# A change to a kernel

A Trainium2 kernel in raw Bass. Each change is traced through the code before it is run; then its result is given, and at the end why.

## The inputs

From the reference program:

~~~python
kernel_name = 'mk_xattn_ffn_d2_seqx_r4_8f49d8'
~~~

The reference program's inputs, by name, type and shape:

~~~text
x: float32 [8, 256, 256]
ctx_768: float32 [8, 256, 192]
mask_BxS_bf1: bool [8, 256]
mask_BxS2_bf1: bool [8, 256]
L0_xattn_Wq: float32 [256, 128]
L0_xattn_Wk: float32 [192, 128]
L0_xattn_Wv: float32 [192, 256]
L0_xattn_W_film_in: float32 [256, 512]
L0_xattn_b_film_in: float32 [512]
L0_xattn_W_film_out: float32 [256, 512]
L0_xattn_b_film_out: float32 [512]
L0_xattn_g_norm_in: float32 [256]
L0_xattn_b_norm_in: float32 [256]
L0_xattn_g_norm_out: float32 [256]
L0_xattn_b_norm_out: float32 [256]
L0_xattn_g_ffn: float32 [256]
L0_xattn_b_ffn: float32 [256]
L0_xattn_W1: float32 [256, 1024]
L0_xattn_b1: float32 [1024]
L0_xattn_W2: float32 [1024, 256]
L0_xattn_b2: float32 [256]
L0_xattn_log_dt: float32 [256]
L0_xattn_A_re: float32 [256, 64]
L0_xattn_A_im: float32 [256, 64]
L0_xattn_C_re: float32 [256, 64]
L0_xattn_C_im: float32 [256, 64]
L0_xattn_D_skip: float32 [256]
L0_xattn_mod_gate: float32 []
L0_ffn_q_nw: float32 [255, 256]
L0_ffn_q_nb: float32 [255]
L0_ffn_q_w1: float32 [256, 256, 16]
L0_ffn_q_b1: float32 [256, 16]
L0_ffn_q_w2: float32 [256, 16, 256]
L0_ffn_q_b2: float32 [256, 256]
L0_ffn_k_nw: float32 [255, 256]
L0_ffn_k_nb: float32 [255]
L0_ffn_k_w1: float32 [256, 256, 16]
L0_ffn_k_b1: float32 [256, 16]
L0_ffn_k_w2: float32 [256, 16, 256]
L0_ffn_k_b2: float32 [256, 256]
L0_ffn_v_nw: float32 [255, 256]
L0_ffn_v_nb: float32 [255]
L0_ffn_v_w1: float32 [256, 256, 16]
L0_ffn_v_b1: float32 [256, 16]
L0_ffn_v_w2: float32 [256, 16, 256]
L0_ffn_v_b2: float32 [256, 256]
L0_ffn_f_nw: float32 [255, 256]
L0_ffn_f_nb: float32 [255]
L0_ffn_f_w1: float32 [256, 256, 16]
L0_ffn_f_b1: float32 [256, 16]
L0_ffn_f_w2: float32 [256, 16, 256]
L0_ffn_f_b2: float32 [256, 256]
L1_xattn_wq: float32 [256, 256]
L1_xattn_bq: float32 [256]
L1_xattn_wk: float32 [192, 256]
L1_xattn_bk: float32 [256]
L1_xattn_wv: float32 [192, 256]
L1_xattn_bv: float32 [256]
L1_xattn_wo: float32 [256, 256]
L1_xattn_bo: float32 [256]
L1_ffn_router_w: float32 [256, 8]
L1_ffn_router_bias: float32 []
L1_ffn_gate_w: float32 [8, 256, 128]
L1_ffn_up_w: float32 [8, 256, 128]
L1_ffn_down_w: float32 [8, 128, 256]
L1_ffn_s_gate_w: float32 [256, 512]
L1_ffn_s_up_w: float32 [256, 512]
L1_ffn_s_down_w: float32 [512, 256]
~~~

## The kernel

This version passes the check below. Parts that the changes do not touch are left out, as marked.

~~~python
from contextlib import ExitStack
import numpy as np
import concourse.bass as bass
from concourse import mybir
ALU = mybir.AluOpType
ACT = mybir.ActivationFunctionType
AX_X = mybir.AxisListType.X
F32 = mybir.dt.float32
BF16 = mybir.dt.bfloat16
I32 = mybir.dt.int32
U8 = mybir.dt.uint8
P = 128
B = 8
S = 256
D = 256
DCTX = 192
CP = DCTX // 2
ST = S // P
DC = D // P
NT = B * ST
# ... lines 21 to 24 left out
NA, NCP = 32, 8
# ... lines 26 to 28 left out
NN, NL, LW, DEPTH = 255, 256, 16, 8
# ... lines 30 to 34 left out
ROUND = 12582912.0
# ... lines 36 to 42 left out
GH = GL * LW
# ... lines 44 to 47 left out
    def __init__(self, handle, per=1):
        self.s = handle
        self.per = per
# ... lines 51 to 71 left out
class Chain:
    def __init__(self, eng, handle, turn=0, per=0):
        self.eng, self.s, self.base, self.per, self.n = eng, handle, turn * per, per, 0
    def mark(self, ins):
        self.n += 1
        ins.then_inc(self.s, 1)
        return self.n
    def wait(self, n=None):
        self.eng.wait_ge(self.s, self.base + (self.n if n is None else n))
# ... lines 81 to 87 left out
class Core:
    def __init__(self, nc, ctx, dram):
        self.nc, self.ctx, self.dram, self.own = nc, ctx, dram, []
        self.x = self.sb(ctx, "x_tokens", [P, NT, D])
        self.ctxT = self.sb(ctx, "ctx_T", [CP, 2, B * S])
        self.ident = self.sb(ctx, "identity", [P, P])
        self.ones_bf = self.sb(ctx, "ones_row_bf16", [P, P], BF16)
        self.minus_half = self.sb(ctx, "minus_half", [P, ST])
# ... lines 96 to 104 stand in the diff
        self.back = self.sb(ctx, "sorted_places", [P, 3, NT], I32)
    def sb(self, ctx, name, shape, dt=F32, side="left"):
        return ctx.enter_context(self.nc.sbuf_tensor(name, shape, dt, side=side))
    def shared(self, ctx, name, *parts):
# ... lines 109 to 111 left out
        for part, n in zip(parts, sizes):
            at = 0
# ... lines 114 to 122 left out
    def ps(self, ctx, name, shape, dt=F32):
        return ctx.enter_context(self.nc.psum_tensor(name, shape, dt))
    def sem(self, name):
        handle = self.nc.alloc_semaphore(name=name)
        self.own.append(handle)
        return handle
# ... lines 129 to 131 left out
        self.own = []
# ... lines 133 to 148 left out
        def sb(name, shape, dt=F32):
            return core.sb(ctx, "a_" + name, shape, dt)
# ... lines 151 to 197 left out
def first_stage(core, ctx, kr, ki, weights, leaves, tokens):
    nc, dram = core.nc, core.dram
    R = H0 * ST
    HALF = R // 2
    HD = D // 2
    with ExitStack() as own:
        def sb(name, shape, dt=F32):
            return core.sb(own, name, shape, dt)
# ... lines 206 to 221 left out
        zr, pair = shared("s4_Z_re_a_pair", [[NCP, HD]], [[HALF, S]])
# ... lines 223 to 234 left out
        neg_mask, half = sb("a_neg_mask", [P, 1]), sb("a_minus_half", [P, ST])
# ... lines 236 to 243 left out
        xnT, qk, score = sb("a_xnT", [P, DC, S]), sb("a_qk", [P, 2, S]), sb("a_score", [P, R, S])
# ... lines 245 to 272 left out
        y_sb, y_ps, xt_pre, xt_sb = sig("a_y"), sig("a_y_ps"), sig("a_xt_pre"), sig("a_xt")
        h_var, h_rs, h_sb = sig("a_h_var"), sig("a_h_rstd"), sig("a_h")
# ... lines 275 to 1080 left out
    def __init__(self, core, ctx):
        self.mv = core.sb(ctx, "token_mean_var", [P, NT, 2])
        self.factor = core.sb(ctx, "token_factor", [P, NT])
class Norms:
    def __init__(self, core, ctx, name, kinds, tiles=ST, lasting=False):
        self.core, self.kinds, self.tiles = core, kinds, tiles
        self.st = core.sb(ctx, name + "_stats", [P, tiles, 6])
        self.mv = core.sb(ctx, name + "_mean_var", [P, kinds, tiles, 2])
        self.rstd = core.sb(ctx, name + "_rstd", [P, kinds, tiles])
        self.half = core.sb(ctx, name + "_minus_half", [P, tiles])
        sem = core.lasting_sem if lasting else core.sem
        self.var = Signal(sem(name + "_var"), kinds)
        self.rs = Signal(sem(name + "_rs"), kinds)
# ... lines 1094 to 1111 left out
GROUP = 8
# ... lines 1113 to 1115 left out
WORD = 23
# ... lines 1117 to 1128 stand in the diff
    def __init__(self, core, ctx):
        self.path = core.sb(ctx, "leaf_path", [P, 2, NL], BF16)
        self.table = core.sb(ctx, "leaf_table", [P, 2, NG8 + 1], BF16)
        self.tri = core.sb(ctx, "earlier_rows", [P, P], BF16)
        self.unit_leaf = core.sb(ctx, "unit_leaf", [P, NG8])
        self.group_no = core.sb(ctx, "group_no", [P, NG8])
        self.row_no = core.sb(ctx, "row_no", [P, 2])
        self.token_no = core.sb(ctx, "token_no", [P, NT])
        self.offset = core.sb(ctx, "bias_row_offset", [P, 4])
        self.margin = core.sb(ctx, "minus_margin", [P, 1])
        self.ints = core.sb(ctx, "leaf_ints", [P, 2 + 4 + NT + 2 * NG8], I32)
        self.power = core.sb(ctx, "word_powers", [P, WORDS], I32)
        self.bit = core.sb(ctx, "word_bits", [P, WORDS])
# ... lines 1142 to 1162 left out
        do(pool.affine_select(out=self.tri[:], in_=self.tri[:], compare_op=ALU.is_gt, fill=0.0,
                              base=0, pattern=[[1, P]], channel_multiplier=-1))
# ... lines 1165 to 1169 left out
        do(pool.affine_select(out=here, in_=here, compare_op=ALU.is_ge, fill=0.0, base=0,
                              pattern=[[-WORD, WORDS]], channel_multiplier=1))
        do(pool.affine_select(out=here, in_=here, compare_op=ALU.is_ge, fill=0.0, base=WORD - 1,
                              pattern=[[WORD, WORDS]], channel_multiplier=-1))
        n = 0
        for width, step, base, by_row in ((2, P, 0, 1), (4, NL, 0, 0), (NT, P, 0, 1),
                                          (NG8, 1, 0, 0), (NG8, P, 0, 1)):
# ... lines 1177 to 1195 left out
class GroupWeights:
    def __init__(self, core, ctx):
        self.w1 = core.sb(ctx, "leaf_w1", [P, DC, NG8 * P])
        self.w2 = core.sb(ctx, "leaf_w2", [P, NG8 * D])
        self.b1 = core.sb(ctx, "leaf_b1", [P, 4, NG8])
        self.rows = core.dram["group_w"]
        self.pair_in = [core.lasting_sem(f"leaf_pair_in{n}") for n in range(PAIRS8)]
        self.b1_in = core.lasting_sem("leaf_b1_in")
        self.loads = 0
    PAIR = 3 * 16
    def load_pair(self, sp, f, pair):
        at = (f * PAIRS8 + pair) * P
        rows = self.rows[at:at + P]
# ... lines 1209 to 1213 left out
    def load_biases(self, sp):
        for f in range(4):
            at = f * PAIRS8 * P
            rows = self.rows[at:at + PAIRS8 * P, DC * GH:DC * GH + 2]
            sp.dma_start(self.b1[:, f, :].rearrange("p (g c) -> p g c", c=2),
                         rows.rearrange("(g p) c -> p g c", p=P)).then_inc(self.b1_in, 16)
class Places:
    def __init__(self, core, ctx, nf):
        self.groups = core.sb(ctx, f"groups{nf}", [P, nf, NT, NG8], BF16)
        self.earlier = core.sb(ctx, f"earlier_groups{nf}", [P, nf, NT + 1, NG8], BF16)
# ... lines 1224 to 1232 stand in the diff
        self.st, self.hold = sb("stats", [P, NT - NEXT * ST, 6]), sb("hold", [P, ST])
        self.side = [sb(f"side{n}", [P, 2, S], BF16) for n in range(2)]
        self.leaf = [sb(f"leaf{n}", [P, 2, S], BF16) for n in range(2)]
        psX, psL, psS = banks
        self.psT = psX[0][:].rearrange("p (c s) -> p c s", c=DC)
        self.psG = psX[1][:, 0:ST * (NG8 + 1)].rearrange("p (t g) -> p t g", t=ST)
        self.psL, self.psS = ([b[:].rearrange("p (c s) -> p c s", c=2) for b in part]
# ... lines 1240 to 1249 stand in the diff
    def sync(self, sp):
        dram = self.core.dram
        for n, f in enumerate("qkv"):
            sp.dma_start(self.nw[:, n, :, :], dram[f"L0_ffn_{f}_nwT"]
                         .rearrange("(c p) n -> p c n", p=P)).then_inc(self.loaded[n], 16)
# ... lines 1255 to 1260 stand in the diff
            q = slice(b * ST, (b + 1) * ST)
            wait_apart(pool, self.var, b - NEXT + 1)
            standard_factors(self.core, pool, do, self.tokens.factor[:, q], self.hold[:],
                             self.tokens.mv[:, q, 1]).then_inc(self.rs, 1)
# ... lines 1265 to 1280 left out
    def dve_first(self, dve, do):
# ... lines 1282 to 1287 left out
        for t in range(NEXT * ST, NT):
            last = dve.bn_aggr(mv[:, t, :], self.st[:, t - NEXT * ST, :])
            if t % ST == ST - 1:
# ... lines 1291 to 1297 stand in the diff
            dve.wait_ge(self.rs, b - NEXT + 1)
# ... lines 1299 to 1319 left out
    def dve_take(self, dve, do, n):
# ... lines 1321 to 1323 left out
        at = slice(b * ST, (b + 1) * ST)
        do.mark(dve.tensor_copy(groups[:, f, at, :], self.psG[:, :, 0:NG8]))
        dve.tensor_copy(self.rows[:, at, leaf_at(f)], self.psG[:, :, NG8]).then_inc(self.G_sb, 1)
        for t in range(b * ST, (b + 1) * ST):
            do.wait()
            last = dve.tensor_tensor(earlier[:, f, t + 1, :], earlier[:, f, t, :],
                                     groups[:, f, t, :], ALU.add)
            if t < NT - 1:
# ... lines 1332 to 1344 stand in the diff
            pe.wait_ge(self.T_sb, b)
# ... lines 1346 to 1382 left out
class LastBiases:
    def __init__(self, core, leaf_i, weights):
        self.core, self.leaf_i, self.weights = core, leaf_i, weights
        self.added = core.lasting_sem("last_biases_added")
# ... lines 1387 to 1394 left out
            self.add(pool, b)
# ... lines 1396 to 1404 stand in the diff
            return core.sb(own, f"{name}_{n}", shape, dt)
        run = [sb(f"start{n}", [P, NG8 // 2 + NG8]) for n in range(2)]
        reach, below = sb("reach", [P, NG8]), sb("below", [P, 2, NG8])
# ... lines 1408 to 1424 stand in the diff
                                          [[B, DC, S], [NT, NG8]])
            ys = [y0, y1]
        else:
            ys, xnT, at = [sb("y", [P, NT * D])], None, sb("at", [P, NT, NG8])
# ... lines 1429 to 1433 left out
        psZ = core.ps(own, f"{name}_psZ", [P, 512])
        counted, count_in, ranked, steps_at, words_ps, words_in = (
# ... lines 1436 to 1451 stand in the diff
        def no(f, u):
# ... lines 1453 to 1466 left out
        def next_group(eng, found, f, u, group):
            if u == 0:
                return 0
            at = u - 1
# ... lines 1471 to 1475 left out
            return eng.snap(here, min_val=max(0, u - NT + 1), max_val=min(u, NG8 - 1))
# ... lines 1477 to 1494 stand in the diff
                        pool.wait_ge(stored[t], 16 * (f - 1))
                    pool.indirect_dma_start(
# ... lines 1497 to 1540 stand in the diff
                                 ys[f % 2][:, t * D:(t + 1) * D]).then_inc(stored[t], 16)
                def pair(f, j):
                    sp.wait_ge(y_ps, no(f - 1, min(2 * j + NT + 1, UNITS)))
                    weights.load_pair(sp, first + f, j)
                if route:
                    route.sync(sp)
# ... lines 1547 to 1564 stand in the diff
                                j += 1
                            store(f, t)
# ... lines 1567 to 1577 left out
            def _(act):
# ... lines 1579 to 1608 left out
                found = [read_words(act, 0)]
# ... lines 1610 to 1626 left out
            @block.vector
# ... lines 1628 to 1634 stand in the diff
                        dve.wait_ge(counted, f + 1)
                        dve.tensor_copy(run[0][:, LOW + 1:], psZ[:, 0:NG8 - 1]
                                        ).then_inc(count_in, 1)
                        dve.wait_ge(count_in, f + 1)
# ... lines 1639 to 1643 left out
                def steps(f, k):
# ... lines 1645 to 1659 left out
                def slots(f, k):
                    if k == 0:
                        dve.wait_ge(ranked, f + 1)
                        ranks = psZ if f else psY[0]
                        do(dve.tensor_tensor(at[:], ranks[:].rearrange("p (t g) -> p t g", g=NG8),
                                             run[1][:, LOW:].unsqueeze(1)
# ... lines 1666 to 1674 stand in the diff
                def pack(f):
                    dve.wait_ge(words_ps, f + 1)
                    dve.tensor_copy(words[0:1, :, f], (psZ if f else psX[0])[0:1, 0:WORDS]
                                    ).then_inc(words_in, 1)
# ... lines 1679 to 1737 stand in the diff
                    if n >= 2:
                        dve.wait_ge(y_ps, n - 1)
                    dve.scalar_tensor_tensor(hT[n % 2][:], xT[:, DC, bass.ds(g * -P + u * P, P)],
                                             leaves.unit_leaf[:, bass.ds(g, 1)], act_h[n % 2][:],
                                             ALU.is_equal, ALU.mult).then_inc(h_sb, 1)
# ... lines 1743 to 1746 left out
                def add(f, u, g):
# ... lines 1748 to 1756 left out
                    dve.tensor_tensor(here, psY[n % 3][:, 0:D], here, ALU.add).then_inc(y_sb, 1)
                for r in run:
# ... lines 1759 to 1764 stand in the diff
                        if i < route.ITEMS:
                            route.dve_sides(dve, i)
# ... lines 1767 to 1772 left out
                        if i == B + 5:
                            slots(0, 0)
# ... lines 1775 to 1784 stand in the diff
                        if i == 2 * B + 4:
                            starts(1, 1)
                        if i == 2 * B + 6:
                            slots(1, 0)
# ... lines 1789 to 1813 stand in the diff
                for n, (f, u) in enumerate(order):
                    now = g
                    read_later(dve, found, f, u)
                    if n + 1 < len(order):
                        g = next_group(dve, found, *order[n + 1], now)
# ... lines 1819 to 1834 stand in the diff
                    for c in range(DC):
# ... lines 1836 to 1843 stand in the diff
                    pe.wait_ge(x_sb, f * NT + tile_needed(u) + 1)
                    pe.wait_ge(w_sb, n + 1)
                    if n >= 2:
                        pe.wait_ge(h_act, n - 1)
# ... lines 1848 to 1852 left out
                def output(f, u, g):
                    n = no(f, u)
                    pe.wait_ge(h_sb, n + 1)
                    if n >= 3:
                        pe.wait_ge(y_sb, n - 2)
                    pe.matmul(psY[n % 3][:, 0:D], hT[n % 2][:], weights.w2[:, bass.ds(g * D, D)],
                              start=True, stop=True).then_inc(y_ps, 1)
# ... lines 1860 to 1867 stand in the diff
                              start=True, stop=True).then_inc(counted, 1)
                def rank(f):
                    if f:
                        pe.wait_ge(count_in, f + 1)
# ... lines 1872 to 1874 left out
                    pe.matmul(out[:], core.ones_bf[:],
                              places.earlier[:, f, 0:NT, :].rearrange("p t g -> p (t g)"),
                              start=False, stop=True).then_inc(ranked, 1)
# ... lines 1878 to 1884 stand in the diff
                    for w in range(WORDS):
# ... lines 1886 to 1911 stand in the diff
                    for i in range(route.ITEMS + 2):
# ... lines 1913 to 1918 left out
                        if i >= 2:
                            route.pe_look_up(pe, i - 2)
                        if i == B + 3:
# ... lines 1922 to 1927 stand in the diff
                        if i == 2 * B + 5:
                            rank(1)
# ... lines 1930 to 1936 stand in the diff
                    pe.wait_ge(slots_in, 1)
                    pe.wait_ge(route.G_sb, route.ITEMS)
                    pe.wait_ge(route.leaf_sb, route.ITEMS)
                    pe.wait_ge(route.side_sb, route.ITEMS)
# ... lines 1941 to 1959 left out
def token_attention(core, leaves, weights, places, rows, leaf_i):
    nc, dram = core.nc, core.dram
    MASKED, SLOTS4 = 127, 4
    with ExitStack() as own:
        def sb(n, shape, dt=F32):
            return core.sb(own, "t_" + n, shape, dt)
        nw, nb = sb("nw", [P, DC, NN]), sb("nb", [P, 2])
# ... lines 1967 to 1987 left out
        mchain, ychain, cchain = (core.sem("t_dve_" + n) for n in ("max", "y", "count"))
        PART = ST * 16
        with nc.Block() as block:
            @block.sync
# ... lines 1992 to 2001 stand in the diff
# ... lines 2002 to 2011 left out
            def _(pool):
# ... lines 2013 to 2224 left out
QC = H1 // 4
HALVES = 2
SUM_ROW = DH1
# ... lines 2228 to 2232 left out
    def __init__(self, core, ctx):
        self.dram = core.dram
        def sb(n, shape):
            return core.sb(ctx, "c_" + n, shape, side="right")
        wq, wk = sb("wq", [P, DC, QC * P]), sb("wk", [CP, 2, QC * P])
        wv, wo = sb("wv", [CP, 2, D]), sb("wo", [P, DC, D])
        bq, bk = sb("bq", [P, QC]), sb("bk", [P, QC])
        bv, bo = sb("bv", [P, D]), sb("bo", [P, D])
        self.buffers = wq, wk, wv, wo, bq, bk, bv, bo
        self.loaded = core.lasting_sem("c_loaded")
# ... lines 2243 to 2257 left out
def second_attention(core, weights, last, ahead, moe_front):
    nc, dram = core.nc, core.dram
    QK_SLOTS = 3
    with ExitStack() as own:
        def sb(n, shape, dt=F32):
            return core.sb(own, "c_" + n, shape, dt)
        wq, wk, wv, wo, bq, bk, bv, bo = weights.buffers
        loaded, N_LOADS = weights.loaded, weights.LOADS
        xn, xnT = sb("xn", [P, ST, D]), sb("xnT", [P, DC, S])
# ... lines 2267 to 2276 left out
        ready, blank = core.sem("c_ready"), core.sem("c_blank")
# ... lines 2278 to 2280 left out
        bias_in, norm, done = (sig("c_" + n) for n in ("bias_in", "norm", "done"))
# ... lines 2282 to 2715 left out
NU = NH + NE
class MoeWeights:
    LOADS = 13
    def __init__(self, core, ctx):
        self.dram = core.dram
        def sb(n, shape, dt=F32):
            return core.sb(ctx, "m_" + n, shape, dt)
        gate, up = sb("gate", [P, NU, DC, P]), sb("up", [P, NU, DC, P])
        down = sb("down", [P, NU, D])
        router = sb("router", [P, DC, NE])
        bias = sb("router_bias", [P, 1])
        lower = sb("lower", [P, NE, NE])
        self.buffers = gate, up, down, router, bias, lower
        self.loaded = core.lasting_sem("m_loaded")
# ... lines 2730 to 2747 left out
    def __init__(self, core, ctx):
        def flag(n):
            return Signal(core.lasting_sem("m_" + n))
        self.core = core
        self.xn = core.sb(ctx, "m_xn", [P, MT, D])
        self.xnT = core.sb(ctx, "m_xnT", [P, DC, MS])
        self.norms = Norms(core, ctx, "m", 1, MT, lasting=True)
        self.norm, self.t_ps, self.t_sb = (flag(n) for n in ("norm", "t_ps", "t_sb"))
        self.ready, self.nchain, self.pchain = (core.lasting_sem("m_" + n) for n in (
            "ready", "dve_norm", "pool"))
# ... lines 2758 to 2760 left out
        do = Chain(dve, self.nchain, b, MT)
# ... lines 2762 to 2770 left out
        do = Chain(pool, self.pchain, i, 1)
# ... lines 2772 to 2782 left out
        def sb(n, shape, dt=F32):
            return core.sb(own, "m_" + n, shape, dt)
        gate, up, down, router, bias, lower = weights.buffers
        loaded, N_LOADS = weights.loaded, weights.LOADS
        xnT = front.xnT
# ... lines 2788 to 2799 left out
        norm, t_ps, t_sb = front.norm, front.t_ps, front.t_sb
        r_ps, cen, exps, weights, shared, out_sb = (
            sig("m_" + n) for n in ("r_ps", "centred", "exps", "weights", "shared", "out_sb"))
        g_ps, g_sb, a_sb, d_ps = (sig("m_" + n, NU) for n in ("g_ps", "g_sb", "a_sb", "d_ps"))
# ... lines 2804 to 2971 left out
def program(nc, dram):
    with ExitStack() as ctx:
        core = Core(nc, ctx, dram)
        leaf_i = core.sb(ctx, "leaf_rows", [P, NT, 4], I32)
        with ExitStack() as tables:
            leaves = Leaves(core, tables)
            tokens = TokenFactors(core, tables)
# ... lines 2979 to 2983 left out
            with ExitStack() as ffn:
                weights = GroupWeights(core, ffn)
                rows = core.sb(ffn, "token_rows", [P, NT, XW])
# ... lines 2987 to 2993 stand in the diff
                last = LastBiases(core, leaf_i, second)
# ... lines 2995 to 3052 left out
def kernel(**inputs):
# ... lines 3054 to 3061 left out
    for name, a in arrays.items():
        feed[f"in_{name}"] = a
        dram[name] = nc.dram_tensor(f"in_{name}", a.shape, _mybir.dt.from_np(a.dtype),
                                    kind="ExternalInput").ap()
    dram["out"] = nc.dram_tensor("out_0", _OUT_SHAPE, F32, kind="ExternalOutput").ap()
# ... lines 3067 to 3069 left out
~~~

## The check

Each version is built for the chip and then run in the instruction-level simulator with its race detector on. The run must end, and the outputs must be finite and agree with the reference within bounds. A version can fail by a data race, a semaphore race, a deadlock, NaN or inf, wrong values, a read of memory that it has not written, or a refusal by the build. The simulator fills memory that was never written with NaN and refuses most reads of bytes that still belong to an earlier tile.

## Change 1, to the kernel above

~~~diff
--- before.py
+++ after.py
@@ -96,9 +96,8 @@
         self.plus_half = self.sb(ctx, "plus_half", [P, ST])
         self.loads = [self.sem("x_loaded"), self.sem("ctx_loaded")]
         self.setup = self.sem("constants_set")
-        self.sorted_x = [nc.dram_tensor(f"sorted_x_{'qkvf'[f]}", (NT * P, width(f)), F32, kind="Internal").ap()
-                         for f in range(3)]
-        self.rows_f = nc.dram_tensor("rows_f", (NT * P, D + 1), F32, kind="Internal").ap()
+        self.rows_x, self.rows_f = (nc.dram_tensor(n, (NT * P, D), F32, kind="Internal").ap()
+                                    for n in ("rows_x", "rows_f"))
         self.rows_out = self.lasting_sem("rows_f_out")
         self.sorted_y = [nc.dram_tensor(f"sorted_y_{f}", (NT * P, D), F32, kind="Internal").ap()
                          for f in "qkvf"]
@@ -1117,12 +1116,9 @@
 WORDS = 2
 assert UNITS - 1 <= WORD * WORDS
 EXPONENT, FRACTION_BITS = 127, 23
-TOKEN = D + 1
 XW = D + 4
 def leaf_at(f):
-    return (D, D + 2, D + 3, D)[f]
-def width(f):
-    return (D + 2, D + 3, XW, D + 2)[f]
+    return D + f
 RIGHT = 0.5
 MARGIN = DEPTH * RIGHT - 1.0
 class Leaves:
@@ -1224,9 +1220,9 @@
 class Routing:
     NF = 3
     ITEMS = B + 2 * B
-    def __init__(self, core, ctx, tokens, leaves, places, rows, leaf_i, nw, xnT, banks):
+    def __init__(self, core, ctx, tokens, leaves, places, rows, nw, xnT, banks):
         self.core, self.tokens, self.leaves = core, tokens, leaves
-        self.places, self.rows, self.leaf_i, self.nw, self.xnT = places, rows, leaf_i, nw, xnT
+        self.places, self.rows, self.nw, self.xnT = places, rows, nw, xnT
         def sb(n, shape, dt=F32):
             return core.sb(ctx, "r_" + n, shape, dt)
         self.nb = sb("nb", [P, self.NF, 2])
@@ -1240,10 +1236,10 @@
                               for part in (psL, psS))
         self.loaded = [core.sem(f"r_loaded{f}") for f in range(self.NF)]
         (self.ready, self.var, self.rs, self.norm, self.T_ps, self.T_sb, self.L_ps, self.side_sb,
-         self.S_ps, self.leaf_sb, self.G_ps, self.G_sb, self.routed, self.leaves_known) = (
+         self.S_ps, self.leaf_sb, self.G_ps, self.G_sb, self.routed, self.rows_out) = (
             core.sem("r_" + n) for n in ("ready", "var", "factor_out", "norm", "T_ps", "T_sb", "L_ps",
                                          "side_sb", "S_ps", "leaf_sb", "G_ps", "G_sb", "routed",
-                                         "leaves_known"))
+                                         "rows_out"))
     MASKED = 127
     def item(self, n):
         return n % B, n // B
@@ -1255,6 +1251,10 @@
             nbs = dram[f"L0_ffn_{f}_nb"].rearrange("(n a) -> n a", a=1)
             sp.dma_start(self.nb[:, n, 0:1], nbs[0:P]).then_inc(self.loaded[n], 16)
             sp.dma_start(self.nb[0:self.MASKED, n, 1:2], nbs[P:NN]).then_inc(self.loaded[n], 16)
+    def store(self, sp, b):
+        sp.wait_ge(self.norm, b + 1)
+        sp.dma_start(self.core.rows_x[b * S:(b + 1) * S, :].rearrange("(t p) d -> p t d", p=P),
+                     self.rows[:, b * ST:(b + 1) * ST, 0:D]).then_inc(self.rows_out, 16)
     def pool(self, pool):
         do = Chain(pool, self.core.sem("r_pool"))
         for b in range(NEXT, B):
@@ -1291,7 +1291,6 @@
                 last.then_inc(self.var, 1)
         self.leaves.convert(dve, do)
         do(dve.memset(self.places.earlier[:, :, 0, :], 0.0))
-        do(dve.tensor_copy(self.rows[:, :, TOKEN], self.leaves.token_no[:]))
     def dve_normal(self, dve, b):
         if b >= NEXT:
             dve.wait_ge(self.var, b - NEXT + 1)
@@ -1332,13 +1331,6 @@
                 do.mark(last)
             else:
                 last.then_inc(self.routed, 1)
-    def dve_leaves(self, dve):
-        dve.wait_ge(self.G_sb, self.ITEMS)
-        for f in range(self.NF):
-            last = dve.tensor_tensor(
-                self.leaf_i[:, :, f], self.rows[:, :, leaf_at(f)],
-                self.leaves.offset[:, f:f + 1].to_broadcast([P, NT]), ALU.add)
-        last.then_inc(self.leaves_known, 1)
     def pe_turn(self, pe, b):
         pe.wait_ge(self.norm, b + 1)
         if b:
@@ -1396,9 +1388,9 @@
     def sync_ahead(self, sp):
         self.weights.load(sp)
 def group_products(core, name, first, nf, leaves, weights, places, rows, beside, gelu=False,
-                   tokens=None, leaf_i=None):
+                   tokens=None):
     nc = core.nc
-    RING, EARLY = 6 if nf > 1 else NT, 3
+    RING = 6 if nf > 1 else NT
     HALF_K = 0.5 * (P - 1)
     with ExitStack() as own:
         def sb(n, shape, dt=F32):
@@ -1408,17 +1400,15 @@
         passed, step = sb("passed", [P, 2]), sb("step", [P, nf])
         words = sb("words", [1, WORDS, nf], I32)
         slot = sb("slot", [P, nf, NT])
-        token_i = sb("token_i", [P, NT], I32) if nf == 1 else None
-        leaf_row = sb("row_leaf", [P, nf, NT], I32)
-        xs = [sb(f"x{n}", [P, XW]) for n in range(RING)]
-        if nf == 1:
-            column_i, column = sb("column_i", [P, P], I32), sb("column", [P, P])
-            tile_row, tile_no = sb("tile_row", [P, 2, NT]), sb("tile_no", [P, NT])
-            is_row = sb("is_row", [P, NT, P], BF16)
-            is_tile, tile_id, row_id = (sb(n, [P, NT, NT], BF16) for n in (
-                "is_tile", "tile_id", "row_id"))
-            numbered, found_ps, column_in = (core.sem(f"{name}_{n}") for n in (
-                "numbered", "found_ps", "column_in"))
+        token_i, leaf_row = (sb(n, [P, nf, NT], I32) for n in ("token_i", "row_leaf"))
+        sorted_leaf = sb("sorted_leaf", [P, nf, NT])
+        xs = [sb(f"x{n}", [P, D]) for n in range(RING)]
+        column_i, column = sb("column_i", [P, P], I32), sb("column", [P, P])
+        tile_row, tile_no = sb("tile_row", [P, 2, NT]), sb("tile_no", [P, NT])
+        is_row, is_tile = sb("is_row", [P, NT, P], BF16), sb("is_tile", [P, NT, NT], BF16)
+        ids = sb("ids", [P, NT, 3, NT], BF16)
+        numbered, found_ps, found_in, column_in = (core.sem(f"{name}_{n}") for n in (
+            "numbered", "found_ps", "found_in", "column_in"))
         xT, nw = core.shared(own, f"{name}_xT", [[DC + 1, NT * P]], [[3, DC, NN]])
         if nf > 1:
             y0, y1, xnT, at = core.shared(own, f"{name}_y", [[NT * D], [NT * D]],
@@ -1436,16 +1426,15 @@
             core.sem(f"{name}_{n}") for n in ("counted", "count_in", "ranked", "steps_at", "words_ps",
                                               "words_in"))
         slots_in, chain = core.sem(name + "_slots_in"), core.sem(name + "_steps")
-        placed = [core.sem(f"{name}_placed{f}") for f in range(nf)]
         tile_in = [core.sem(f"{name}_tile_in{n}") for n in range(RING)]
         stored, seeded = ([core.sem(f"{name}_{w}{t}") for t in range(NT)] for w in (
             "stored", "seeded"))
-        x_ps, x_sb, w_sb, h_ps, h_act, h_sb, y_ps, y_sb, blank, token_in = (
+        x_ps, x_sb, w_sb, h_ps, h_act, h_sb, y_ps, y_sb, blank = (
             core.sem(f"{name}_{n}") for n in ("x_ps", "x_sb", "w_sb", "h_ps", "h_act", "h_sb",
-                                              "y_ps", "y_sb", "blank", "token_in"))
+                                              "y_ps", "y_sb", "blank"))
         route = None
         if tokens:
-            route = Routing(core, own, tokens, leaves, places, rows, leaf_i, nw, xnT,
+            route = Routing(core, own, tokens, leaves, places, rows, nw, xnT,
                             (psX, psH, psY[1:3]))
         pair_base = weights.loads
         weights.loads += nf
@@ -1477,18 +1466,17 @@
         with nc.Block() as block:
             @block.gpsimd
             def _(pool):
-                def place(f):
-                    pool.wait_ge(slots_in, f + 1)
-                    if route:
-                        pool.wait_ge(route.norm, B)
-                        pool.wait_ge(route.G_sb, (f + 1) * B)
-                    for t in range(NT):
-                        pool.indirect_dma_start(
-                            core.sorted_x[first + f],
-                            bass.IndirectOffsetOnAxis(core.back[:, f, t:t + 1], 0),
-                            rows[:, t, 0:width(first + f)], None).then_inc(placed[f], 16)
+                def gather(f, t):
+                    n = f * NT + t
+                    if t == 0:
+                        pool.wait_ge(found_in, f + 1)
+                    if n >= RING:
+                        pool.wait_ge(x_ps, n - RING + 1)
+                    pool.indirect_dma_start(
+                        xs[n % RING][:], None, core.rows_x if route else core.rows_f,
+                        bass.IndirectOffsetOnAxis(token_i[:, f, t:t + 1], 0)
+                        ).then_inc(tile_in[n % RING], 16)
                 def seed(f, t):
-                    pool.wait_ge(token_in, f * NT + t + 1)
                     if f == 1:
                         pool.wait_ge(slots_in, nf)
                     if f > 1:
@@ -1497,44 +1485,30 @@
                         ys[f % 2][:, t * D:(t + 1) * D], None, core.dram["group_b2"],
                         bass.IndirectOffsetOnAxis(leaf_row[:, f, t:t + 1], 0)
                         ).then_inc(seeded[t], 16)
-                def gather():
-                    pool.iota(column_i[:], pattern=[[1, P]], base=0, channel_multiplier=0
-                              ).then_inc(column_in, 1)
-                    pool.wait_ge(core.rows_out, 16 * B)
-                    pool.wait_ge(token_in, NT)
-                    for t in range(NT):
-                        pool.indirect_dma_start(
-                            xs[t][:, 0:D + 1], None, core.rows_f,
-                            bass.IndirectOffsetOnAxis(token_i[:, t:t + 1], 0)
-                            ).then_inc(tile_in[t], 16)
+                pool.iota(column_i[:], pattern=[[1, P]], base=0, channel_multiplier=0
+                          ).then_inc(column_in, 1)
                 if route:
                     route.pool(pool)
-                    place(0)
-                    pool.wait_ge(route.G_sb, route.ITEMS)
-                    for t in range(NT):
-                        seed(0, t)
-                    for f in range(1, nf):
-                        place(f)
-                    for f in range(1, nf):
-                        for t in range(NT):
+                    pool.wait_ge(route.rows_out, 16 * B)
+                    for f in range(nf):
+                        for t in range(RING):
+                            gather(f, t)
+                        if f == 0:
+                            pool.wait_ge(route.G_sb, route.ITEMS)
+                        for t in range(RING):
+                            seed(f, t)
+                        for t in range(RING, NT):
+                            gather(f, t)
                             seed(f, t)
                 else:
-                    gather()
+                    pool.wait_ge(core.rows_out, 16 * B)
+                    for t in range(NT):
+                        gather(0, t)
                     for t in range(NT):
                         pool.wait_ge(tile_in[t], 16)
                     beside.pool_ahead(pool)
             @block.sync
             def _(sp):
-                def tile(f, t):
-                    n = f * NT + t
-                    if t == 0:
-                        sp.wait_ge(placed[f], 16 * NT)
-                    if n >= RING:
-                        sp.wait_ge(x_ps, n - RING + 1)
-                        sp.wait_ge(token_in, n - RING + 1)
-                    sp.dma_start(xs[n % RING][:, 0:width(first + f)],
-                                 core.sorted_x[first + f][t * P:(t + 1) * P, :]
-                                 ).then_inc(tile_in[n % RING], 16)
                 def store(f, t):
                     sp.wait_ge(y_sb, no(f, last_unit(t)) + 1)
                     sp.dma_start(core.sorted_y[first + f][t * P:(t + 1) * P, :],
@@ -1547,18 +1521,11 @@
                     weights.load_biases(sp)
                     for j in range(PAIRS8):
                         weights.load_pair(sp, first, j)
-                    for t in range(RING):
-                        tile(0, t)
+                        if j % 2:
+                            route.store(sp, j // 2)
                 for f in range(nf):
-                    if route:
-                        for t in range(RING, NT):
-                            tile(f, t)
                     if f + 1 < nf:
-                        for j in range(EARLY):
-                            pair(f + 1, j)
-                        for t in range(RING):
-                            tile(f + 1, t)
-                        j = EARLY
+                        j = 0
                         for t in range(NT):
                             while j < PAIRS8 and 2 * j + NT + 1 <= last_unit(t) + 1:
                                 pair(f + 1, j)
@@ -1628,7 +1595,6 @@
             def _(dve):
                 do = Chain(dve, chain)
                 LOW = NG8 // 2
-                AHEAD, SOON = 5, (38, 30)
                 here = at[:].rearrange("p t g -> p (t g)")
                 def starts(f, k):
                     if k == 0:
@@ -1666,9 +1632,6 @@
                                              .to_broadcast([P, NT, NG8]), ALU.add))
                         do(dve.tensor_tensor(here, here, places.groups[:, f]
                                              .rearrange("p t g -> p (t g)"), ALU.mult))
-                    elif nf == 1:
-                        do(dve.tensor_reduce(slot[:, f, :], at[:], AX_X, ALU.add))
-                        do(dve.tensor_copy(core.back[:, f, :], slot[:, f, :]))
                     else:
                         do(dve.tensor_reduce(slot[:, f, :], at[:], AX_X, ALU.add))
                         dve.tensor_copy(core.back[:, f, :], slot[:, f, :]).then_inc(slots_in, 1)
@@ -1679,59 +1642,76 @@
                 def rank_later(f, u):
                     if f or nf == 1:
                         return
+                    if u == 1:
+                        steps(1, 0)
+                    if u == 2:
+                        steps(1, 1)
                     if u == 3:
+                        found_tokens(1)
+                    if u == 6:
                         pack(1)
-                    if u == 6:
+                    if u == 9:
                         starts(2, 0)
-                    if u == 7:
+                    if u == 10:
                         starts(2, 1)
-                    if u == 8:
+                    if u == 13:
+                        slots(2, 0)
+                    if u == 14:
+                        slots(2, 1)
+                    if u == 15:
+                        locate(2, 0)
+                    if u == 16:
+                        locate(2, 1)
+                    if u == 18:
                         steps(2, 0)
-                    if u == 9:
+                    if u == 19:
                         steps(2, 1)
-                    if u == 11:
-                        slots(2, 0)
-                    if u == 12:
-                        slots(2, 1)
-                    if u == 17:
+                    if u == 20:
+                        found_tokens(2)
+                    if u == 24:
                         pack(2)
                 def number_tokens():
                     dve.wait_ge(column_in, 1)
                     do.mark(dve.tensor_copy(column[:], column_i[:]))
                     do(dve.tensor_scalar(tile_no[:], leaves.token_no[:], leaves.row_no[:, 0:1],
                                          None, ALU.subtract))
-                def locate():
+                def locate(f, k):
                     tile, place = tile_row[:, 0], tile_row[:, 1]
-                    do(dve.tensor_scalar(tile, slot[:, 0, :], -HALF_K, 1.0 / P, ALU.add, ALU.mult))
-                    do(dve.tensor_scalar(tile, tile, ROUND, ROUND, ALU.add, ALU.subtract))
-                    do.mark(dve.scalar_tensor_tensor(place, tile, -float(P), slot[:, 0, :],
-                                                     ALU.mult, ALU.add))
-                    do(dve.tensor_tensor(is_tile[:], tile.unsqueeze(2).to_broadcast([P, NT, NT]),
-                                         column[:, 0:NT].unsqueeze(1).to_broadcast([P, NT, NT]),
-                                         ALU.is_equal))
-                    do.mark(dve.tensor_tensor(tile_id[:], is_tile[:],
-                                              tile_no[:].unsqueeze(2).to_broadcast([P, NT, NT]),
-                                              ALU.mult))
-                    do(dve.tensor_scalar(row_id[:], is_tile[:], leaves.row_no[:, 0:1], None,
-                                         ALU.mult))
-                    half = NT // 2
-                    for n in range(2):
-                        q = slice(n * half, (n + 1) * half)
-                        dve.tensor_tensor(is_row[:, q],
-                                          place[:, q].unsqueeze(2).to_broadcast([P, half, P]),
-                                          column[:].unsqueeze(1).to_broadcast([P, half, P]),
-                                          ALU.is_equal).then_inc(numbered, 1)
-                    dve.wait_ge(found_ps, 1)
-                    dve.tensor_copy(token_i[:], psZ[:, 0:NT]).then_inc(token_in, NT)
-                def token(f, t):
-                    if nf == 1:
-                        return
-                    n = f * NT + t
-                    dve.wait_ge(tile_in[n % RING], 16 * (n // RING + 1))
-                    at = leaf_at(first + f)
-                    dve.tensor_tensor(leaf_row[:, f, t:t + 1], xs[n % RING][:, at:at + 1],
-                                      leaves.offset[:, first + f:first + f + 1], ALU.add
-                                      ).then_inc(token_in, 1)
+                    if k == 0:
+                        do(dve.tensor_scalar(tile, slot[:, f, :], -HALF_K, 1.0 / P, ALU.add,
+                                             ALU.mult))
+                        do(dve.tensor_scalar(tile, tile, ROUND, ROUND, ALU.add, ALU.subtract))
+                        do.mark(dve.scalar_tensor_tensor(place, tile, -float(P), slot[:, f, :],
+                                                         ALU.mult, ALU.add))
+                        do(dve.tensor_tensor(is_tile[:],
+                                             tile.unsqueeze(2).to_broadcast([P, NT, NT]),
+                                             column[:, 0:NT].unsqueeze(1).to_broadcast([P, NT, NT]),
+                                             ALU.is_equal))
+                        for n, value in enumerate((tile_no[:], rows[:, :, leaf_at(first + f)])):
+                            do.mark(dve.tensor_tensor(
+                                ids[:, :, 2 * n], is_tile[:],
+                                value.unsqueeze(2).to_broadcast([P, NT, NT]), ALU.mult))
+                        do(dve.tensor_scalar(ids[:, :, 1], is_tile[:], leaves.row_no[:, 0:1], None,
+                                             ALU.mult))
+                    else:
+                        half = NT // 2
+                        for n in range(2):
+                            q = slice(n * half, (n + 1) * half)
+                            dve.tensor_tensor(is_row[:, q],
+                                              place[:, q].unsqueeze(2).to_broadcast([P, half, P]),
+                                              column[:].unsqueeze(1).to_broadcast([P, half, P]),
+                                              ALU.is_equal).then_inc(numbered, 1)
+                def found_tokens(f):
+                    dve.wait_ge(found_ps, f + 1)
+                    found = psZ[:, 0:3 * NT].rearrange("p (k t) -> p k t", k=3)
+                    do.mark(dve.tensor_copy(sorted_leaf[:, f], found[:, 2]))
+                    do(dve.tensor_copy(tile_row[:, 0], found[:, 0]))
+                    do.mark(dve.tensor_tensor(token_i[:, f], tile_row[:, 0], found[:, 1], ALU.add))
+                    do.mark(dve.tensor_tensor(
+                        leaf_row[:, f], sorted_leaf[:, f],
+                        leaves.offset[:, first + f:first + f + 1].to_broadcast([P, NT]), ALU.add))
+                    do.wait()
+                    dve.tensor_copy(tile_row[:, 1, 0:1], tile_row[:, 0, 0:1]).then_inc(found_in, 1)
                 def leaf_only(f, u, g):
                     n = no(f, u)
                     dve.wait_ge(h_act, n + 1)
@@ -1759,6 +1739,7 @@
                     do(dve.memset(r[:], 0.0))
                 if route:
                     route.dve_first(dve, do)
+                    number_tokens()
                     for i in range(route.ITEMS + 2):
                         if i + 2 < B:
                             route.dve_normal(dve, i + 2)
@@ -1775,10 +1756,16 @@
                         if i == B + 6:
                             slots(0, 1)
                         if i == B + 7:
+                            locate(0, 0)
+                        if i == B + 8:
+                            locate(0, 1)
+                        if i == B + 9:
                             steps(0, 0)
-                        if i == B + 8:
+                        if i == B + 10:
+                            found_tokens(0)
+                        if i == B + 11:
                             steps(0, 1)
-                        if i == B + 11:
+                        if i == 2 * B:
                             pack(0)
                         if i == 2 * B + 3:
                             starts(1, 0)
@@ -1789,25 +1776,24 @@
                         if i == 2 * B + 7:
                             slots(1, 1)
                         if i == 2 * B + 8:
-                            steps(1, 0)
+                            locate(1, 0)
                         if i == 2 * B + 9:
-                            steps(1, 1)
-                    route.dve_leaves(dve)
+                            locate(1, 1)
                 else:
                     for k in range(2):
                         starts(0, k)
                     number_tokens()
                     for k in range(2):
                         slots(0, k)
-                    locate()
+                    for k in range(2):
+                        locate(0, k)
+                    found_tokens(0)
                     for k in range(2):
                         steps(0, k)
                     pack(0)
                 found = [read_words(dve, 0)]
                 for t in range(3):
                     clear(0, t)
-                for t in range(AHEAD):
-                    token(0, t)
                 g = next_group(dve, found, 0, 0, 0)
                 leaf_only(0, 0, g)
                 order = [(f, u) for f in range(nf) for u in range(UNITS)]
@@ -1819,16 +1805,14 @@
                         leaf_only(*order[n + 1], g)
                     if nf == 1 and u + 3 < NT:
                         clear(f, u + 3)
-                    if nf > 1 and u + AHEAD < NT:
-                        token(f, u + AHEAD)
-                    elif f + 1 < nf and 0 <= u - SOON[f] < AHEAD:
-                        token(f + 1, u - SOON[f])
                     add(f, u, now)
                     rank_later(f, u)
             @block.tensor
             def _(pe):
                 def turn(f, t):
                     n = f * NT + t
+                    if t == 0:
+                        pe.wait_ge(found_in, f + 1)
                     pe.wait_ge(tile_in[n % RING], 16 * (n // RING + 1))
                     if n >= 2:
                         pe.wait_ge(x_sb, n - 1)
@@ -1836,8 +1820,7 @@
                         pe.transpose(psX[n % 2][:, c * P:(c + 1) * P],
                                      xs[n % RING][:, c * P:(c + 1) * P], core.ident[:])
                     pe.transpose(psX[n % 2][:, DC * P:(DC + 1) * P],
-                                 xs[n % RING][:, leaf_at(first + f):leaf_at(first + f) + 1]
-                                 .to_broadcast([P, P]),
+                                 sorted_leaf[:, f, t:t + 1].to_broadcast([P, P]),
                                  core.ident[:]).then_inc(x_ps, 1)
                 def hidden(f, u, g):
                     n = no(f, u)
@@ -1860,8 +1843,8 @@
                 def count(f):
                     if route:
                         pe.wait_ge(route.routed, f + 1)
-                    if f == 1:
-                        pe.wait_ge(count_in, 1)
+                    if f:
+                        pe.wait_ge(found_in, f)
                     if f > 1:
                         pe.wait_ge(words_in, f)
                     pe.matmul(psZ[:, 0:NG8], core.ones_bf[:], places.earlier[:, f, NT, :],
@@ -1878,7 +1861,7 @@
                 def words_of(f):
                     pe.wait_ge(steps_at, f + 1)
                     if f:
-                        pe.wait_ge(slots_in, f + 1)
+                        pe.wait_ge(found_in, f + 1)
                     elif route:
                         pe.wait_ge(route.T_sb, B)
                     out = psZ if f else psX[0]
@@ -1886,26 +1869,29 @@
                         last = pe.matmul(out[0:1, w:w + 1], leaves.bit[:, w:w + 1], step[:, f:f + 1],
                                          start=True, stop=True)
                     last.then_inc(words_ps, 1)
-                def find_tokens():
-                    pe.wait_ge(count_in, 1)
+                def find_tokens(f):
+                    pe.wait_ge(slots_in, f + 1)
                     for t in range(NT):
                         if t % (NT // 2) == 0:
-                            pe.wait_ge(numbered, 1 + t // (NT // 2))
-                        pe.matmul(psZ[:, 0:NT], is_row[:, t, :], tile_id[:, t, :],
-                                  start=(t == 0), stop=False)
-                        last = pe.matmul(psZ[:, 0:NT], is_row[:, t, :], row_id[:, t, :],
-                                         start=False, stop=(t == NT - 1))
+                            pe.wait_ge(numbered, 2 * f + 1 + t // (NT // 2))
+                        last = pe.matmul(psZ[:, 0:3 * NT], is_row[:, t, :],
+                                         ids[:, t].rearrange("p k t -> p (k t)"),
+                                         start=(t == 0), stop=(t == NT - 1))
                     last.then_inc(found_ps, 1)
                 def rank_later(f, u):
                     if f or nf == 1:
                         return
-                    if u == 1:
+                    if u == 0:
+                        find_tokens(1)
+                    if u == 4:
                         words_of(1)
-                    if u == 5:
+                    if u == 7:
                         count(2)
-                    if u == 8:
+                    if u == 10:
                         rank(2)
-                    if u == 15:
+                    if u == 17:
+                        find_tokens(2)
+                    if u == 22:
                         words_of(2)
                 if route:
                     route.pe_turn(pe, 0)
@@ -1922,6 +1908,8 @@
                             count(0)
                             rank(0)
                         if i == B + 10:
+                            find_tokens(0)
+                        if i == 2 * B - 1:
                             words_of(0)
                         if i == 2 * B + 3:
                             count(1)
@@ -1930,7 +1918,7 @@
                 else:
                     count(0)
                     rank(0)
-                    find_tokens()
+                    find_tokens(0)
                     words_of(0)
                 found = [read_words(pe, 0)]
                 if route:
@@ -1992,10 +1980,9 @@
             def _(sp):
                 def store(b):
                     sp.wait_ge(y_sb, b + 1)
-                    sp.wait_ge(g_sb, b + 1)
                     sp.dma_start(core.rows_f[b * S:(b + 1) * S, :]
                                  .rearrange("(t p) d -> p t d", p=P),
-                                 rows[:, b * ST:(b + 1) * ST, 0:D + 1]).then_inc(core.rows_out, 16)
+                                 rows[:, b * ST:(b + 1) * ST, 0:D]).then_inc(core.rows_out, 16)
                 sp.dma_start(nw[:], dram["L0_ffn_f_nwT"].rearrange("(c p) n -> p c n", p=P)
                              ).then_inc(loaded, 16)
                 nbs = dram["L0_ffn_f_nb"].rearrange("(n a) -> n a", a=1)
@@ -2987,7 +2974,7 @@
                 with ExitStack() as placing:
                     places = Places(core, placing, 3)
                     core.phase(group_products, "gq", 0, 3, leaves, weights, places, rows, None,
-                               tokens=tokens, leaf_i=leaf_i)
+                               tokens=tokens)
                 places = Places(core, ffn, 1)
                 core.phase(token_attention, leaves, weights, places, rows, leaf_i)
                 second = SecondWeights(core, ctx)
~~~

### Trace

1. Hunks, in order.
   - Core: `sorted_x` goes. `rows_x` and `rows_f` become DRAM `(NT*P, D)`.
   - Constants: `leaf_at(f)` becomes `D + f`; `width` and `TOKEN` go.
   - Routing: `leaf_i`, `leaves_known` and `dve_leaves` go. `rows_out` and `store` come.
   - Buffers: `token_i` and `leaf_row` are `[P, nf, NT]`; `sorted_leaf`, `ids [P, NT, 3, NT]` and `found_in` are new; `xs` shrinks to `D` columns.
   - Pool: indirect `gather(f, t)` replaces the scatter `place`, and seeds lose `token_in`.
   - Sync: tile loads go, row stores are interleaved with the weight pairs, and `j` starts at 0.
   - DVE: the `rank_later` schedule, `locate(f, k)`, `found_tokens(f)` and the route-loop indices change.
   - PE: `turn`, `count`, `words_of`, `find_tokens(f)` and their indices change.
   - `token_attention` stores `D` columns without its `g_sb` wait; the `group_products` call drops `leaf_i`.

2. Constants. `B = 8`, `ST = 2`, `NT = 16`. The `[P, NT]` and `NG8` uses with `NL = 256` and `GROUP = 8` give NG8 = 32, UNITS = 47 (46 fits `WORD * WORDS = 46`) and PAIRS8 = 16. `ITEMS = B + 2 * B` = 24, so the route loop runs i = 0..25.

3. Do the DRAM rows arrive before the gather? `store` runs for odd j, b = 0..7, and each adds 16 to `rows_out`, 128 in all. It waits `self.norm >= b + 1`. Pool waits `route.rows_out, 16 * B` = 128. The full count means that the data has landed, as the Trainium skill's DMA page states. Row `(2b + t) * 128 + p` of `rows_x` is token tile·128 + row, matching the ids. Every row is written.

4. Are the ids exact in BF16? `tile_no` is a multiple of 128 up to 1920, `row_no` is at most 127 and a leaf is at most 255: all fit 8 significant bits. `find_tokens` writes `psZ[:, 0:48]`, 192 bytes of one bank, `start` only at t = 0. In `found_tokens` each instruction has at most one PSUM input. `found[:, 0] + found[:, 1]` is the token and `found[:, 2]` the leaf, the slots filled by `ids[:, :, 2 * n]` and `ids[:, :, 1]`. Values agree.

5. Is psZ protected between its users? count(0) is read in starts(0), then find(0) waits `slots_in >= 1`. count(1) waits `found_in >= 1`, rank(1) waits `count_in >= 2`, find(1) waits `slots_in >= 2`, words_of(1) waits `found_in >= 2`, and count(2) waits `words_in >= 2`. The third round repeats this. Each reuse follows the DVE read, so no race is seen there.

6. Can the gather ring starve? gather(0, 6) waits `x_ps >= 1`, and gather(1, 0), n = 16, waits `x_ps >= 11` and `found_in >= 2`. seed(1, 0) waits `slots_in >= 3`, produced by DVE at unit 14 of f = 0. gather(2, 0), n = 32, waits `x_ps >= 27`. These point backwards only. Seeds of f = 1 overwrite `at` after all three `slots_in`, since `y1` starts where `at` lies.

7. The route-loop indices on DVE, as numbers with B = 8:
   - i = 13, 14: slots(0, 0), slots(0, 1).
   - i = 15, 16: locate(0, 0), locate(0, 1).
   - i = 17: steps(0, 0), from `if i == B + 9`.
   - i = 18: found_tokens(0), from `if i == B + 10`.
   - i = 19: steps(0, 1), from `if i == B + 11`.
   - i = 16: pack(0), from `if i == 2 * B`.
   
   The source order suggests that `2 * B` comes after `B + 11`, but 16 is less than 19. In program order pack(0) precedes both halves of steps(0, ·).

8. On PE: count(0) and rank(0) at i = 11, find_tokens(0) at i = 18 (`B + 10`), and words_of(0) at i = 15 (`2 * B - 1`). So words_of(0) is reached before find_tokens(0). It begins `pe.wait_ge(steps_at, f + 1)`, which is `steps_at >= 1`.

9. Who can raise `steps_at` to 1? words_of multiplies `leaves.bit` by `step[:, f:f + 1]`, the product of `steps(f, k)`. The body of steps is left out, so whether k = 0 or k = 1 increments is not visible. The earliest candidate is DVE i = 17 and the likely one i = 19. Does either come before DVE needs PE again? At i = 16 pack(0) executes `dve.wait_ge(words_ps, f + 1)`, `words_ps >= 1`. The only printed increment of `words_ps` is `last.then_inc(words_ps, 1)` in words_of, behind the PE wait.
   - PE at i = 15: stopped at `steps_at >= 1`, value 0.
   - DVE: cannot pass i = 16, since `words_ps` is 0.
   - steps(0, 0) at i = 17 is behind that wait in the same DVE stream.
   
   The cycle closes. The old placement was steps at 15 and 16, words_of at 18, pack at 19, which ran forwards.

10. Could DVE stop even sooner? Its side work for item 16 presumably needs PE's products of that item, which PE at i = 15 has not issued. Those lines are left out; the cycle does not depend on them.

11. Are the unit-loop placements in `rank_later` also circular? find(1) PE 0, found_tokens(1) DVE 3, words_of(1) PE 4, pack(1) DVE 6, count(2) PE 7, starts(2, 0) DVE 9, rank(2) PE 10, slots DVE 13 and 14, locate DVE 15 and 16, find(2) PE 17, found_tokens(2) DVE 20, words_of(2) PE 22, pack(2) DVE 24. All increase, so they close. The fault is confined to f = 0 in the route loop.

12. Removed writes: `dve_leaves` filled `leaf_i[:, :, 0:3]`. Any readers in `token_attention` and `LastBiases` would stand in left-out lines, so nothing is claimed about them; they would run after this block anyway. The dropped `g_sb` wait matches a store that no longer includes column D.

13. Weighing. Data flow, ids, ring and psZ reuse close. The index order in the first routing phase gives a PE/DVE cycle on `steps_at` and `words_ps`, independent of timing, in the first `group_products` block. The forecast is a hang there, before any output value is produced. The remaining doubt is the unprinted increment of `steps_at`.

Verdict before the run: it deadlocks (chance of passing: 4 in 100).

### Result

The version deadlocked.

~~~text
DeadlockException: Deadlock detected!
simulate(): machine quiescent with 5 timeline(s) still parked — deadlock:
  Core 0: DVE waits for PE, PE waits for DVE.
  The program has branches, so an instruction said to be still to come may never run.
  Core 0: DVE is stuck at I-9028 (EventSemaphore, just before kernel.py:1316): r_L_ps (Sem191) is 16 and must be >= 17. PE I-13933 (Matmult, kernel.py:1353) would add 1, but comes 7 instructions after I-13924, where PE is stuck; 7 more instructions would add to it.
  Core 0: PE is stuck at I-13924 (EventSemaphore, just before kernel.py:1869): gq_steps_at (Sem130) is 0 and must be >= 1. DVE I-9094 (TensorTensor, kernel.py:1624) would add 1, but comes 42 instructions after I-9028, where DVE is stuck; 2 more instructions would add to it.
  Core 0: PL is stuck at I-4849 (RegisterMove, just before kernel.py:1475): gq_found_in (Sem125) is 0 and must be >= 1. DVE I-9077 (TensorCopy, kernel.py:1714) would add 1, but comes 31 instructions after I-9028, where DVE is stuck; 2 more instructions would add to it.
  Core 0: ACT is stuck at I-5594 (EventSemaphore, just before kernel.py:1273): r_S_ps (Sem193) is 15 and must be >= 16. PE I-13939 (Matmult, kernel.py:1362) would add 1, but comes 12 instructions after I-13924, where PE is stuck; 8 more instructions would add to it.
  Core 0: SP is stuck at I-5293 (DMACopy, kernel.py:1206): gq_y_ps (Sem179) is 0 and must be >= 17. PE I-14209 (Matmult, kernel.py:1841) would add 1, but comes 201 instructions after I-13924, where PE is stuck; 140 more instructions would add to it.
~~~

## Trying a fix

Steps 8 to 10 found it: PE holds `gq_steps_at` at 0 in `words_of(0)`, i = 15, while DVE needs `r_L_ps` 17 for item 16. The increment, I-9094, follows I-9077's `found_in`, so `steps(0, 1)`, i = 19, raises it. `words_of(0)` and `pack(0)` must follow that.

~~~diff
--- before.py
+++ after.py
@@ -1766,5 +1766,5 @@
                         if i == B + 11:
                             steps(0, 1)
-                        if i == 2 * B:
+                        if i == 2 * B + 5:
                             pack(0)
                         if i == 2 * B + 3:
@@ -1910,5 +1910,5 @@
                         if i == B + 10:
                             find_tokens(0)
-                        if i == 2 * B - 1:
+                        if i == 2 * B + 4:
                             words_of(0)
                         if i == 2 * B + 3:
~~~

DVE finishes `steps(0, 1)` at i = 19, PE runs `words_of(0)` at 20 and DVE runs `pack(0)` at 21, so these waits point backwards. `words_of(0)` writes `psX[0]`, apart from the `psZ` round of f = 1. The remaining risk is a fault behind the hang: readers of `leaf_i` that lost `dve_leaves`, or a left-out writer of the last leaf column that does not use `leaf_at(3)`. Chance of passing: 77 in 100.

The patched version passed the check.

The run confirms that the two moves suffice in the simulator; the patched version was not run on a chip. The patch cures the fault, and the `leaf_i` and leaf-column risks raised no failure. `words_of(0)` and `pack(0)` now come five trips later than change 1 put them; the rest of the change stays. Neither move was tested alone. Another order would run both halves of `steps(0, k)` before DVE's wait for item 16; left-out lines decide whether that holds, and it was not run.

## Why change 1 failed

The deciding rule: each queue passes its waits in program order, so the work that a wait rests on must be reachable without anything that stands behind that wait. Before the change the order of `steps`, `words_of` and `pack` by trip number protected these lines.

A second cycle lay behind the reported one (not run alone): `pack(0)` at `2 * B` waited for `words_ps`, raised only by `words_of`, ahead of DVE's own steps. Moving only `words_of(0)` would have left that deadlock.

The Trainium skill's debugging page lists an unsatisfiable set of semaphore waits as a hang cause, so a chip would hang too (not run).

The trace in hindsight. The forecast of a deadlock was right. Steps 7 and 8 decided it by working out 15, 16 and 19 as numbers. Step 9 is false in "At i = 16 pack(0) executes": DVE stops earlier in that trip, at a wait of the routing item, and never reaches `pack(0)`. Step 13 repeats this as a cycle "on `steps_at` and `words_ps`"; that pair also lies in the code, but it is not the one reported. Step 10 guessed the reported stop from left-out lines, and the message settles it. The message also places the `steps_at` increment after `found_tokens(0)`, closing step 9's doubt. The patched version passed, which bears out step 11's placements in the unit loop under the check. Step 12's claim that the `leaf_i` readers run later follows from the order of the calls printed in `program`, though the body of `phase` is left out.

To carry over. When calls are rescheduled across engines by loop index, evaluate every index as a number, above all where the guards mix forms such as `2 * B` and `B + 11`, and check each wait's producer against its place on the other queue, including the ordinary per-item waits between them.
